# A change to a kernel

A Trainium2 kernel in raw Bass. Each change is traced through the code before it is run; then its result is given, and at the end why.

## The inputs

From the reference program:

~~~python
kernel_name = 'mk_cond_resid_d2_seqx_r8_35dda5'
~~~

The reference program's inputs, by name, type and shape:

~~~text
x: float32 [128, 32, 128]
cond_1024: float32 [128, 128]
L0_cond_gate_w: float32 [384, 4]
L0_cond_gate_b: float32 [4]
L0_cond_time_w: float32 [128, 8]
L0_cond_time_b: float32 [8]
L0_cond_ew1: float32 [4, 128, 512]
L0_cond_eb1: float32 [4, 512]
L0_cond_ew2: float32 [4, 512, 128]
L0_cond_eb2: float32 [4, 128]
L0_cond_sw1: float32 [128, 512]
L0_cond_sb1: float32 [512]
L0_cond_sw2: float32 [512, 128]
L0_cond_sb2: float32 [128]
L1_cond_router_W: float32 [256, 8]
L1_cond_router_bias: float32 [8]
L1_cond_w1: float32 [128, 256]
L1_cond_w3: float32 [128, 256]
L1_cond_w2: float32 [256, 128]
L1_cond_W1e: float32 [8, 128, 128]
L1_cond_W2e: float32 [8, 128, 128]
~~~

## The kernel

This version passes the check below. Parts that the changes do not touch are left out, as marked.

~~~python
from contextlib import ExitStack
import concourse.bass as bass
from concourse import mybir
ALU = mybir.AluOpType
ACT = mybir.ActivationFunctionType
AX = mybir.AxisListType.X
F32 = mybir.dt.float32
F32R = mybir.dt.float32r
BF16 = mybir.dt.bfloat16
P = 128
L = 32
LH = L // 3
# ... lines 13 to 15 left out
SH = E0
E1, HS1 = 8, 256
C1 = HS1 // P
TB = 4
BW = TB * P
HW = BW // 2
NB = L // TB
NBM = 2 * LH // TB
NBP = NB - NBM
BIG = 3.0e38
WHOLE = {e: [(e, 0, BW)] for e in (0, 1, 2, 3, SH)}
BOTH = [(1, 0, HW), (2, HW, BW)]
JOBS = {"mixed": [WHOLE[SH], WHOLE[0], WHOLE[3], BOTH],
        "proprio": [WHOLE[SH], WHOLE[0], WHOLE[1], WHOLE[2], WHOLE[3]]}
# ... lines 30 to 41 stand in the diff
N_L1W = O_W2E + E1 * P
L1_PIECES = ((0, O_W1E), (O_W1E, O_W2E), (O_W2E, N_L1W))
# ... lines 44 to 51 stand in the diff
            self.halves = step * 4 + 4 * start
            self.adds = step * 3 + 3 * start
        elif kind == "proprio":
            past = start - NBM
            self.pairs = step * 10 + (8 * NBM + 10 * past)
            self.halves = step * 5 + (4 * NBM + 5 * past)
            self.adds = step * 4 + (3 * NBM + 4 * past)
        else:
            self.pairs = step * L1_PAIRS + (L0_PAIRS + L1_PAIRS * start)
            self.shared = step * C1 + C1 * start
            self.routed = step * 4 + 4 * start
            self.chunks = step * E1 + E1 * start
        self.at = step * BW + start * BW
        self.columns = slice(self.at, self.at + BW) if isinstance(step, int) else bass.ds(self.at, BW)
    def shifted(self, by):
        at = self.at + by * BW
        return slice(at, at + BW) if isinstance(self.at, int) else bass.ds(at, BW)
def l0_last_adds(kind):
    return len(JOBS[kind]) - 1
def build(nc, x, cond, gate_w, gate_b, time_w, time_b, ew1, eb1, ew2, eb2, sw1, sb1, sw2, sb2,
          router_W, router_bias, w1, w3, w2, W1e, W2e, out):
    ctx = ExitStack()
    with ctx:
        def sb(name, shape, dt=F32):
            return ctx.enter_context(nc.sbuf_tensor("sb_" + name, shape, dt))
        def sem(name):
            return ctx.enter_context(nc.semaphore(name))
# ... lines 79 to 85 stand in the diff
        xhi, xlo = sb("xhi", [P, L * P], F32R), sb("xlo", [P, L * P], F32R)
        raw = sb("raw", [P, E0 + 1, 2 * H0])
        whi, wlo = sb("whi", [P, E0 + 1, 2 * H0], F32R), sb("wlo", [P, E0 + 1, 2 * H0], F32R)
        raw1 = raw[:, :, :].rearrange("p e n -> p (e n)")[:, 0:N_L1W]
        vhi, vlo = sb("vhi", [P, N_L1W], F32R), sb("vlo", [P, N_L1W], F32R)
        h = sb("h", [P, 2, 2, BW])
        hhi, hlo = sb("hhi", [P, 2, 2, BW], F32R), sb("hlo", [P, 2, 2, BW], F32R)
# ... lines 93 to 103 stand in the diff
        vrow = sb("vrow", [1, 20])
        gw = sb("gw", [P, 3, E0])
        tw = sb("tw", [P, 2 * E0])
        rw = sb("rw", [P, 2, E1])
        rsplit = sb("rsplit", [P, 2, E1], F32R)
# ... lines 109 to 116 left out
        rows = sb("rows", [P, 24])
# ... lines 118 to 121 left out
        wdiag = sb("wdiag", [E0, E0, P])
        wmask = sb("wmask", [E0, 3, P])
        wb = sb("wb", [P, E0, P])
# ... lines 125 to 141 stand in the diff
        w_hi_done = sem("w_hi_done")
        w_ready = sem("w_ready")
        v_hi_done, v_ready = sem("v_hi_done"), sem("v_ready")
# ... lines 145 to 150 left out
        part_ready = sem("part_ready")
        y_used = sem("y_used")
        part_weighted = sem("part_weighted")
        base_added = sem("base_added")
        adds_done = sem("adds_done")
# ... lines 156 to 162 stand in the diff
        bank_read = sem("bank_read")
        bT_turned, bT_ready = sem("bT_turned"), sem("bT_ready")
        c_tanh, c_turned, rows_mm, rows_ready = sem("c_tanh"), sem("c_turned"), sem("rows_mm"), sem("rows_ready")
        c_ready = sem("c_ready")
        silu_ready = sem("silu_ready")
        agg_ready, agg_turned, aggT_ready = sem("agg_ready"), sem("agg_turned"), sem("aggT_ready")
        logits0, shifted0, exp0 = sem("logits0"), sem("shifted0"), sem("exp0")
        wbe_ready, w_turned, wd_ready = sem("wbe_ready"), sem("w_turned"), sem("wd_ready")
# ... lines 171 to 186 stand in the diff
                src = (sw1, sw2)[layer - 1] if e == SH else (ew1, ew2)[layer - 1][e]
                if layer == 2:
                    src = src.rearrange("(c h) d -> h c d", c=C0)
                sp.dma_start(raw[:, e, W_COLUMNS[layer]], src).then_inc(w_in[e][layer - 1], 16)
            sp.dma_start(hw(xnat)[:, :, 0:TB, :], hw(x)[:, :, 0:TB, :]).then_inc(xnat_in[0], 16)
            sp.dma_start(cnat[:, :], cond).then_inc(c_in, 16)
# ... lines 193 to 195 left out
            sp.dma_start(hw(xnat)[:, :, TB:, :], hw(x)[:, :, TB:, :]).then_inc(xnat_in[1], 16)
            weights(0, 2)
            sp.dma_start(tw[:, :], time_w).then_inc(rows_in, 16)
            sp.dma_start(vrow[:, 4:12], time_b.rearrange("(a h) -> a h", a=1)).then_inc(rows_in, 16)
            sp.dma_start(rw[:, :, :], router_W.rearrange("(j p) e -> p j e", j=2)).then_inc(rows_in, 16)
            sp.dma_start(vrow[:, 12:20], router_bias.rearrange("(a h) -> a h", a=1)).then_inc(rows_in, 16)
# ... lines 202 to 208 left out
            sp.dma_start(staged, mixed(x, TB)).then_inc(x_in, 16)
            sp.wait_ge(w_ready, len(W_ORDER))
            for at, n, src in ((O_W1, HS1, w1), (O_W3, HS1, w3),
                               (O_W2, C1 * P, w2.rearrange("(c h) d -> h c d", c=C1)),
                               (O_W1E, E1 * P, W1e.rearrange("e c h -> c e h")),
                               (O_W2E, E1 * P, W2e.rearrange("e h d -> h e d"))):
                sp.dma_start(raw1[:, at:at + n], src).then_inc(v_in, 16)
            with sp.Fori(0, NBM - 3) as r:
                sp.wait_ge(x_turned, r + 3)
                sp.dma_start(staged, mixed(x, r * 2 + 6)).then_inc(x_in, 16)
# ... lines 219 to 232 stand in the diff
            pool.memset(warm[:, 0:1], 0.0).then_inc(warm_ready, 1)
            pool.memset(ident[:, :], 0.0).then_inc(consts, 1)
            pool.memset(mask3[:, :], 1.0).then_inc(consts, 1)
            pool.memset(ones[:, :], 1.0).then_inc(consts, 1)
            for e in range(E1):
                pool.memset(order[:, e:e + 1], float(E1 - e)).then_inc(consts, 1)
            pool.wait_ge(consts, 3 + E1)
            def diagonal(tile):
                return pool.affine_select(out=tile[:, :], in_=tile[:, :], compare_op=ALU.not_equal, fill=1.0,
                                          base=0, pattern=[[-1, P]], channel_multiplier=1)
            diagonal(ident).then_inc(consts, 1)
            pool.affine_select(out=mask3[:, 0:2], in_=mask3[:, 0:2], compare_op=ALU.not_equal, fill=0.0,
                               base=-2, pattern=[[1, 2]], channel_multiplier=1).then_inc(consts, 1)
            for dst, src in ((brow[16:20, :], sb1.rearrange("(c h) -> c h", c=C0)),
# ... lines 247 to 262 stand in the diff
                                   ALU.subtract).then_inc(x_ready, 1)
            def w_lo(n):
                e, columns = W_ORDER[n][0], W_COLUMNS[W_ORDER[n][1]]
                pool.wait_ge(w_hi_done, n + 1)
                pool.tensor_tensor(wlo[:, e, columns], raw[:, e, columns], whi[:, e, columns].bitcast(F32),
                                   ALU.subtract).then_inc(w_ready, 1)
            def v_lo(n):
                at, end = L1_PIECES[n]
                pool.wait_ge(v_hi_done, n + 1)
                pool.tensor_tensor(vlo[:, at:end], raw1[:, at:end], vhi[:, at:end].bitcast(F32),
                                   ALU.subtract).then_inc(v_ready, 1)
            def add_base(b):
                pool.wait_ge(y_used, b.index + 1)
                pool.wait_ge(wb_ready, 2)
                if b.first:
                    pool.wait_ge(adds_done, 2)
                if b.kind == "mixed":
                    other = base[:, 0:2, :].unsqueeze(2).to_broadcast([P, 2, 2, P])
                    own = acc[:, :].rearrange("p (a b c) -> p a b c", a=2, b=2)
                else:
                    other = base[:, 2, :].unsqueeze(1).to_broadcast([P, TB, P])
                    own = acc[:, :].rearrange("p (b c) -> p b c", b=TB)
                pool.tensor_tensor(own, own, other, ALU.add).then_inc(base_added, 1)
            def add_part(b, j):
                pool.wait_ge(part_ready, b.adds + j)
                if b.first:
                    pool.wait_ge(*((y_used, 1) if j == 1 else (adds_done, 1) if j == 2 else (base_added, 1)))
                elif j == 1:
# ... lines 291 to 301 stand in the diff
            def l0_block(b, next_x, hooks=None):
                if b.first:
                    x_lo(b, b.shifted(1), 2)
                    for j in (1, 2):
                        weight_part(b, j)
                        add_part(b, j)
                    add_base(b)
                    add_part(b, 3)
                    return
                for j in range(len(JOBS[b.kind])):
                    if j == 0:
                        add_base(b)
                    else:
                        add_part(b, j)
                    if j == 1 and next_x:
                        x_lo(b, b.shifted(1), b.index + 2)
                    if hooks:
                        hooks(j)
            steps = [0]
            def link(ins):
# ... lines 322 to 351 stand in the diff
                act.wait_ge(xT_done, number)
                act.activation(xhi[:, columns], xT[:, columns], ACT.Copy).then_inc(xhi_done, 1)
            def w_hi(n):
# ... lines 355 to 357 left out
                columns = W_COLUMNS[layer]
                act.activation(whi[:, e, columns], raw[:, e, columns], ACT.Copy).then_inc(w_hi_done, 1)
            def hidden_l0(b, p):
                buf = p % 2
                for j in range(2):
# ... lines 363 to 366 left out
                    for e, lo, hi in JOBS[b.kind][p // 2]:
                        last = act.activation(h[:, buf, j, lo:hi], z[:, 2 * buf + j, lo:hi],
# ... lines 369 to 375 left out
            def l0_block(b, next_x, hooks=None):
                for p in range(2 * len(JOBS[b.kind])):
                    hidden_l0(b, p)
                    if p == 4 and next_x:
                        x_hi(b.shifted(1), b.index + 2)
                    if hooks:
                        hooks(p)
# ... lines 383 to 389 left out
            def sixth_hooks(p):
                if p < 3:
                    at, end = L1_PIECES[p]
                    act.wait_ge(v_in, 16 * 5)
                    act.activation(vhi[:, at:end], raw1[:, at:end], ACT.Copy).then_inc(v_hi_done, 1)
                if p == 4:
                    exp_router(0, EARLY, 1)
# ... lines 397 to 405 stand in the diff
                    n = b.chunks + (2 * (p - 2) + j + 1 - (E1 if before else 0))
                    act.wait_ge(gated, n)
                    if j == 0:
                        act.wait_ge(mm2_done, b.pairs + (p - 1 - (L1_PAIRS if before else 0)))
                    act.activation(hhi[:, p % 2, j, :], h[:, p % 2, j, :], ACT.Copy).then_inc(ghi_done, 1)
            def copy_out(number):
                act.wait_ge(out_turned, number)
                if not (isinstance(number, int) and number == 1):
                    act.wait_ge(stored, (number - 1) * 32)
                act.activation(ostage, y[:, 1, :].rearrange("p (t d) -> p t d", t=TB),
                               ACT.Copy).then_inc(bank_read, 1)
# ... lines 417 to 420 left out
            def l1_block(b, hooks=None):
                for p in range(L1_PAIRS):
                    buf = p % 2
                    if p == 0 and not b.first:
                        gated_hi(b, L1_PAIRS - 1, True)
                    if p > 2:
                        gated_hi(b, p - 1, False)
                    act.wait_ge(split_done, b.pairs + (p - 1))
                    if p < C1:
                        act.wait_ge(z_ready, b.pairs * 2 + (2 * p + 1))
                        act.activation(h[:, buf, 0, :], z[:, 2 * buf, :], ACT.Tanh, scale=0.5).then_inc(h_ready, 1)
                    else:
                        act.wait_ge(z_ready, b.pairs * 2 + (2 * p + 2))
                        act.activation(h[:, buf, :, :], z[:, 2 * buf:2 * buf + 2, :], ACT.Gelu).then_inc(h_ready, 1)
                    if p == 1:
                        shared_chunk_hi(b, 0)
                        shared_chunk_hi(b, 1)
                    if p == 3 and not b.first:
# ... lines 439 to 448 stand in the diff
            act.activation(csig[:, 0, :], cnat[:, :], ACT.Tanh, scale=0.5).then_inc(c_tanh, 1)
            w_hi(0)
            x_hi(slice(0, BW), 1)
# ... lines 452 to 455 left out
            with act.Fori(0, NBM - 1) as r:
                l0_block(Block("mixed", 1, r), True)
            l0_block(Block("proprio", NBM), True)
            l0_block(Block("proprio", NBM + 1), True, sixth_hooks)
# ... lines 460 to 467 stand in the diff
            for k in range(PEELED):
                l1_block(Block("l1", k, first=k == 0), early_hooks(k))
            with act.Fori(0, NB - PEELED) as r:
                l1_block(Block("l1", PEELED, r))
# ... lines 472 to 474 left out
        def _(pe):
# ... lines 476 to 479 left out
            def turn_x(number, positions=None):
# ... lines 481 to 484 left out
                for t in range(TB):
                    src = xstage[:, t, :] if positions is None else xnat[:, positions[t], :]
                    last = pe.transpose(m[:, 0, t * P:(t + 1) * P], src, ident[:, :])
                last.then_inc(x_turned, 1)
            def first_layer_l0(b, p, by=0):
                buf = p % 2
# ... lines 491 to 494 left out
                for j in range(2):
                    c = 2 * (p % 2) + j
                    for e, lo, hi in JOBS[b.kind][p // 2]:
                        cols = bass.ds(b.at + lo, hi - lo)
                        last = three(z[:, 2 * buf + j, lo:hi], whi[:, e, c * P:(c + 1) * P],
                                     wlo[:, e, c * P:(c + 1) * P], xhi[:, cols], xlo[:, cols], True, True)
                    last.then_inc(z_ready, 1)
            def second_layer_l0(b, p):
                n_jobs = len(JOBS[b.kind])
                j0, buf = p // 2, p % 2
                bank = (n_jobs - 1 - j0) % 2
# ... lines 506 to 514 left out
                for j in range(2):
                    c = 2 * (p % 2) + j
                    for n, (e, lo, hi) in enumerate(segments):
                        at = H0 + c * P
                        last = three(y[:, bank, lo:hi], whi[:, e, at:at + P], wlo[:, e, at:at + P],
# ... lines 520 to 522 left out
            def l0_block(b, following, next_x, hooks=None):
                n = 2 * len(JOBS[b.kind])
                for p in range(n):
                    if b.first and p % 2 == 0 and p + 2 < n:
                        pe.wait_ge(w_ready, {0: 2, 2: 5, 4: 7}[p])
                    if p + 2 < n:
                        first_layer_l0(b, p + 2)
                    else:
                        following(p + 2 - n)
                    if b.first and p in (0, 2):
                        pe.wait_ge(w_ready, 3 if p == 0 else 4)
                    second_layer_l0(b, p)
                    if p == 1 and b.first:
                        pe.wait_ge(xT_done, 1)
                        turn_x(2, (2, 3, LH + 2, LH + 3))
                    elif p == 1 and next_x:
                        turn_x(b.index + 2)
                    if hooks:
                        hooks(p)
# ... lines 542 to 552 left out
            def gate_means():
                pe.wait_ge(rows_ready, 1)
                pe.wait_ge(agg_ready, 2)
                for j in range(3):
                    last = pe.transpose(m[:, 1, j * P:(j + 1) * P], agg[:, j, :], ident[:, :])
# ... lines 558 to 581 left out
            def route(block, dst, first):
                pe.wait_ge(x1_ready, 2 * (block + 1))
                for t in range(block * TB, (block + 1) * TB):
                    at = slice(t * P, (t + 1) * P)
                    to = (t - first) * 2 * E1
                    pe.matmul(dst[:, to:to + 2 * E1], xhi[:, at], rsplit[:, :, :].rearrange("p k e -> p (k e)"),
                              start=True, stop=False, skip_group_check=True)
# ... lines 589 to 600 stand in the diff
                    pe.wait_ge(r_ready, 2)
                if 2 <= p < 2 + NBM:
                    route(p - 2, m[:, 1, :], 0)
            def sixth_hooks(p):
                if p == 2:
# ... lines 606 to 622 stand in the diff
                    offsets = (O_W1 + p * P, O_W3 + p * P)
                else:
                    offsets = tuple(O_W1E + (2 * (p - 2) + j) * P for j in range(2))
# ... lines 626 to 638 stand in the diff
                    pe.wait_ge(v_ready, 3)
                if p == 0 and b.first:
                    pe.wait_ge(part_ready, L0_PARTS)
                elif p == 0:
                    pe.wait_ge(y_used, b.index + NB)
                pe.wait_ge(split_done, b.pairs + (p + 1))
                if p < 2:
                    at = O_W2 + p * P
                    last = three(y[:, 0, :], vhi[:, at:at + P], vlo[:, at:at + P],
                                 hhi[:, buf, 0, :], hlo[:, buf, 0, :], p == 0, False)
                else:
                    for j in range(2):
                        at = O_W2E + (2 * (p - 2) + j) * P
                        last = three(y[:, 0, :], vhi[:, at:at + P], vlo[:, at:at + P],
# ... lines 653 to 677 stand in the diff
                        second_layer_l1(b, p)
                    if p == 1 and not b.first:
                        turn_out(b.index)
                    if hooks:
                        hooks(p)
# ... lines 683 to 686 left out
            pe.wait_ge(consts, 5 + E1)
# ... lines 688 to 692 left out
            pe.wait_ge(w_ready, 1)
            first_layer_l0(b, 0)
            pe.wait_ge(b_in, 16 * 4)
            pe.transpose(y[:, 0, 0:21], brow[:, :], ident[0:21, 0:21]).then_inc(bT_turned, 1)
# ... lines 697 to 699 left out
            with pe.Fori(0, NBM - 1) as r:
                l0_block(Block("mixed", 1, r), lambda p: first_layer_l0(Block("mixed", 2, r), p), True)
            for k, hooks in ((NBM, fifth_hooks), (NBM + 1, sixth_hooks)):
                l0_block(Block("proprio", k), lambda p, k=k: first_layer_l0(Block("proprio", k + 1), p), True, hooks)
            l0_block(Block("proprio", NB - 1), lambda p: first_layer_l1(Block("l1", 0, first=True), p),
# ... lines 705 to 724 stand in the diff
        def _(dve):
            steps = [0]
            def link(ins):
                steps[0] += 1
                ins.then_inc(dve_step, 1)
                dve.wait_ge(dve_step, steps[0])
            def tt(out_, a, b_, op):
                return dve.tensor_tensor(out_, a, b_, op)
            def x_copy(columns, number):
                dve.wait_ge(x_turned, number)
                dve.tensor_copy(xT[:, columns], m[:, 0, :]).then_inc(xT_done, 1)
            def split_l0(b, p):
                buf = p % 2
                if p % 2 == 0:
                    dve.wait_ge(hi_act, b.halves + (p // 2 + 1))
                else:
# ... lines 741 to 743 left out
                    dve.tensor_copy(hhi[:, buf, :, :], h[:, buf, :, :]).then_inc(hi_dve, 1)
                    dve.wait_ge(hi_dve, b.halves + (p // 2 + 1))
                tt(hlo[:, buf, :, :], h[:, buf, :, :], hhi[:, buf, :, :].bitcast(F32),
                   ALU.subtract).then_inc(split_done, 1)
            def job_out(b, j, columns):
                n_jobs = len(JOBS[b.kind])
                bank = (n_jobs - 1 - j) % 2
                dve.wait_ge(mm2_done, b.pairs + (2 * j + 2))
                if j == 0:
                    if not b.first:
                        dve.wait_ge(x1_ready, b.index * 2)
# ... lines 755 to 764 stand in the diff
                    shape = dict(a=2, b=2)
                    src = y[:, bank, :].rearrange("p (a b c) -> p a b c", **shape)
                    dst = part[:, j % 2, :].rearrange("p (a b c) -> p a b c", **shape)
                else:
                    e = JOBS[b.kind][j][0][0]
                    weights = wb[:, e, :].unsqueeze(1).to_broadcast([P, TB, P])
                    src = y[:, bank, :].rearrange("p (b c) -> p b c", b=TB)
                    dst = part[:, j % 2, :].rearrange("p (b c) -> p b c", b=TB)
                tt(dst, src, weights, ALU.mult).then_inc(part_ready, 1)
            def close_l0(b, steps=(0, 1)):
                if 0 in steps:
                    dve.wait_ge(adds_done, b.adds + l0_last_adds(b.kind))
                    dve.tensor_copy(xhi[:, b.columns], acc[:, :]).then_inc(x1hi_done, 1)
                    dve.tensor_copy(xT[:, b.columns], acc[:, :]).then_inc(x1_ready, 1)
# ... lines 779 to 783 left out
            def l0_block(b, before, next_x, hooks=None):
                n_jobs = len(JOBS[b.kind])
                for p in range(2 * n_jobs):
                    split_l0(b, p)
                    if p == 3 and next_x:
                        x_copy(b.shifted(1), b.index + 2)
                    if before is not None and p == 0:
                        job_out(before, len(JOBS[before.kind]) - 1, before.columns)
                    if before is not None and p == 1:
                        close_l0(before)
                    if hooks:
                        hooks(p)
                    if p >= 2 and p % 2 == 0:
                        job_out(b, p // 2 - 1, b.columns)
# ... lines 798 to 802 left out
            def positions_sum(k):
                dve.wait_ge(xnat_in[k], 16)
                if k < 2:
                    src = hw(xnat)[:, :, 0:TB, :] if k == 0 else hw(xnat)[:, :, TB:, :]
# ... lines 807 to 862 left out
            def first_hooks(p):
                if p == 0:
# ... lines 865 to 867 left out
                    dve.tensor_copy(rows[:, :], m[:, 1, 384:408]).then_inc(rows_ready, 1)
# ... lines 869 to 876 left out
                if p == 6:
                    dve.tensor_copy(rsplit[:, 0, :], rw[:, 0, :]).then_inc(r_ready, 1)
                    dve.wait_ge(r_ready, 1)
                    tt(rsplit[:, 1, :], rw[:, 0, :], rsplit[:, 0, :].bitcast(F32), ALU.subtract).then_inc(r_ready, 1)
                if p == 7:
# ... lines 882 to 893 stand in the diff
                best, denom, inverse, over, half = (g1s[:, k, t0:t1] for k in range(5))
                def wide(v):
                    return v.unsqueeze(2).to_broadcast([P, t, E1])
                found = chosen if step < 4 else second
                if step == 0:
                    dve.wait_ge(exp1, number)
# ... lines 900 to 921 left out
                if step == 9:
                    link(dve.reciprocal(inverse, half))
                    link(tt(inverse, inverse, over, ALU.mult))
                    dve.tensor_scalar(half, over, -0.5, 0.5, ALU.mult, ALU.add).then_inc(gates_scaled, 1)
            def sixth_hooks(p):
                if p == 3:
                    logits_l1(0, EARLY, 1)
                if p >= 5:
                    choose_l1(p - 5, 0, EARLY, 1)
            def last_hooks(p):
                if p < 5:
# ... lines 933 to 942 stand in the diff
                    dve.wait_ge(ghi_done, b.chunks + (2 * (p - 2) + j + 1))
                    last = tt(hlo[:, buf, j, :], h[:, buf, j, :], hhi[:, buf, j, :].bitcast(F32), ALU.subtract)
                last.then_inc(split_done, 1)
            def gate_shared(b):
                for p in range(C1):
                    dve.wait_ge(h_ready, b.pairs + (p + 1))
                    dve.wait_ge(z_ready, b.pairs * 2 + (2 * p + 2))
                    dve.scalar_tensor_tensor(out=h[:, p, 1, :], in0=h[:, p, 0, :], scalar=1.0, in1=z[:, 2 * p, :],
                                             op0=ALU.add, op1=ALU.mult).then_inc(half_gated, 1)
                    dve.wait_ge(half_gated, b.shared + (p + 1))
                    dve.scalar_tensor_tensor(out=h[:, p, 0, :], in0=h[:, p, 1, :], scalar=0.5,
                                             in1=z[:, 2 * p + 1, :], op0=ALU.mult, op1=ALU.mult).then_inc(swiglu, 1)
                if not b.first:
                    close_l1(b.pairs, b.index, b.shifted(-1))
                for p in range(C1):
                    dve.wait_ge(shared_hi, b.shared + (p + 1))
                    tt(hlo[:, p, 0, :], h[:, p, 0, :], hhi[:, p, 0, :].bitcast(F32),
                       ALU.subtract).then_inc(split_done, 1)
# ... lines 961 to 967 stand in the diff
                gate_shared(b)
                if between:
                    between(0)
                for p in range(C1, L1_PAIRS):
                    gate_routed(b, p, between)
# ... lines 973 to 993 left out
            tt(xlo[:, 0:BW], xT[:, 0:BW], xhi[:, 0:BW].bitcast(F32), ALU.subtract).then_inc(x_ready, 1)
# ... lines 995 to 1000 left out
            l0_block(Block("proprio", NBM), Block("mixed", NBM - 1), True)
            l0_block(Block("proprio", NBM + 1), Block("proprio", NBM), True, sixth_hooks)
            l0_block(Block("proprio", NB - 1), Block("proprio", NB - 2), False, last_hooks)
            l1_block(Block("l1", 0, first=True), first_l1)
# ... lines 1005 to 1012 stand in the diff
_INS = ["x", "cond_1024"] + ["L0_cond_" + n for n in _L0] + ["L1_cond_" + n for n in _L1]
_OUTS = [((P, L, P), "float32")]
# ... lines 1015 to 1025 left out
    for i, (shape, dtype) in enumerate(_OUTS):
# ... lines 1027 to 1031 left out
~~~

## The check

Each version is built for the chip and then run in the instruction-level simulator with its race detector on. The run must end, and the outputs must be finite and agree with the reference within bounds. A version can fail by a data race, a semaphore race, a deadlock, NaN or inf, wrong values, a read of memory that it has not written, or a refusal by the build. The simulator fills memory that was never written with NaN and refuses most reads of bytes that still belong to an earlier tile.

## Change 1, to the kernel above

~~~diff
--- before.py
+++ after.py
@@ -30,12 +30,11 @@
 L0_PAIRS = 2 * (NBM * 4 + NBP * 5)
 RUN = 2 * TB
 RUNS = L // RUN
-TURNS = {0: 1, 1: 2, 3: 3}
-PEELED = max(TURNS) + 1
+LATE_TURN = 3
+PEELED = LATE_TURN + 1
 EARLY = L - RUN
 L0_PARTS = NBM * 3 + NBP * 4
 L1_PAIRS = C1 + E1 // 2
-SELECT = 3 * E1
 O_W1, O_W3, O_W2 = 0, HS1, 2 * HS1
 O_W1E = O_W2 + C1 * P
 O_W2E = O_W1E + E1 * P
@@ -44,8 +43,9 @@
 W_ORDER = ((SH, 1), (0, 1), (SH, 2), (0, 2), (3, 0), (1, 0), (2, 0))
 W_COLUMNS = {0: slice(0, 2 * H0), 1: slice(0, H0), 2: slice(H0, 2 * H0)}
 class Block:
-    def __init__(self, kind, start, step=0, first=False):
-        self.kind, self.first = kind, first
+    def __init__(self, kind, start, step=0, first=False, of_parity=None):
+        self.kind, self.first, self.parity = kind, first, start % 2
+        self.of_parity = start // 2 if of_parity is None else of_parity
         self.index = step + start
         if kind == "mixed":
             self.pairs = step * 8 + 8 * start
@@ -79,7 +79,6 @@
         z = ctx.enter_context(nc.psum_tensor("ps_z", [P, 4, BW], F32))
         y = ctx.enter_context(nc.psum_tensor("ps_y", [P, 2, BW], F32))
         m = ctx.enter_context(nc.psum_tensor("ps_m", [P, 2, BW], F32))
-        y16, m16 = y[:, :, :].bitcast(BF16), m[:, :, :].bitcast(BF16)
         xnat = sb("xnat", [P, L, P])
         xstage = sb("xstage", [P, TB, P])
         xT = sb("xT", [P, L * P])
@@ -93,11 +92,9 @@
         acc = sb("acc", [P, BW])
         part = sb("part", [P, 2, BW])
         ident = sb("ident", [P, P])
-        ident16 = sb("ident16", [P, P], BF16)
         ones = sb("ones", [E0, P])
         mask3 = sb("mask3", [E0, 3])
         order = sb("order", [P, E1])
-        select = sb("select", [SELECT, E1, P], BF16)
         brow = sb("brow", [21, P])
         bT = sb("bT", [P, 21])
         e2row = sb("e2row", [E0, P])
@@ -125,17 +122,19 @@
         base = sb("base", [P, 3, P])
         g1 = sb("g1", [P, 5, L, E1])
         g1s = sb("g1s", [P, 5, L])
-        gparts = sb("gparts", [P, L, 3, E1], BF16)
-        spare = xnat[:, :, :].rearrange("p l d -> p (l d)")
-        gT = spare[0:SELECT, 0:L * P // 2].bitcast(BF16)
-        x2T = spare[:, L * P // 2:L * P // 2 + BW]
-        ostage = spare[:, L * P // 2 + BW:L * P // 2 + 2 * BW].rearrange("p (t d) -> p t d", t=TB)
+        gates = sb("gates", [P, NB, E1, TB])
+        gT = sb("gT", [RUN * E1, RUNS, P])
+        raw_flat = raw[:, :, :].rearrange("p e n -> p (e n)")
+        wide_gates = [xnat[:, :, :].rearrange("p l d -> p (l d)"), raw_flat[:, 0:E1 * BW]]
+        x2T = raw_flat[:, E1 * BW:(E1 + 1) * BW]
+        ostage = raw_flat[:, (E1 + 1) * BW:(E1 + 2) * BW].rearrange("p (t d) -> p t d", t=TB)
+        gates_row = nc.dram_tensor("gates_row", [NB, E1 * BW], F32, kind="Internal").ap()
         x_in, rows_in, gates_in = sem("x_in"), sem("rows_in"), sem("gates_in")
         xnat_in = [sem(f"xnat_in{k}") for k in range(3)]
         c_in, b_in = sem("c_in"), sem("b_in")
         w_in = [[sem(f"w{k}_in{e}") for k in (1, 2)] for e in range(E0 + 1)]
         v_in = sem("v_in")
-        consts, late_consts, warm_ready = sem("consts"), sem("late_consts"), sem("warm_ready")
+        consts, warm_ready = sem("consts"), sem("warm_ready")
         x_turned = sem("x_turned")
         xhi_done, xT_done = sem("xhi_done"), sem("xT_done")
         x_ready = sem("x_ready")
@@ -156,7 +155,8 @@
         x1hi_done, x1_ready = sem("x1hi_done"), sem("x1_ready")
         half_gated, swiglu = sem("half_gated"), sem("swiglu")
         shared_hi = sem("shared_hi")
-        gb_ready = sem("gb_ready")
+        row_written = sem("row_written")
+        wide_in = [sem("wide_in_even"), sem("wide_in_odd")]
         gated = sem("gated")
         ghi_done = sem("ghi_done")
         out_turned, stored = sem("out_turned"), sem("stored")
@@ -171,16 +171,16 @@
         wb_mm, wb_ready = sem("wb_mm"), sem("wb_ready")
         logits1, logits1_ready, exp1 = sem("logits1"), sem("logits1_ready"), sem("exp1")
         gates_scaled = sem("gates_scaled")
-        gparts_ready, g_turned, gT_ready = sem("gparts_ready"), sem("g_turned"), sem("gT_ready")
+        gates_ready, g_turned, gT_ready = sem("gates_ready"), sem("g_turned"), sem("gT_ready")
         pool_step = sem("pool_step")
         dve_step = sem("dve_step")
         block = ctx.enter_context(nc.Block())
         def hw(tensor):
             return tensor[:, 0:2 * LH, :].rearrange("p (s l) d -> p s l d", s=2)
+        def part_of(b, j):
+            return x2T if b.first and j == 1 else part[:, j % 2, :]
         @block.sync
         def _(sp):
-            def two_positions(tensor, at):
-                return tensor[:, bass.ds(at, 2), :]
             def mixed(tensor, at):
                 return hw(tensor)[:, :, bass.ds(at, TB // 2), :]
             def weights(e, layer):
@@ -219,14 +219,29 @@
             with sp.Fori(0, NBP) as r:
                 sp.wait_ge(x_turned, r + NBM)
                 sp.dma_start(xstage[:, :, :], x[:, bass.ds(r * TB + 2 * LH, TB), :]).then_inc(x_in, 16)
-            def store(first, second, copied):
-                sp.wait_ge(bank_read, copied + 1)
-                sp.dma_start(two_positions(out, first), ostage[:, 0:2, :]).then_inc(stored, 16)
-                sp.dma_start(two_positions(out, second), ostage[:, 2:4, :]).then_inc(stored, 16)
-            with sp.Fori(0, NBM) as r:
-                store(r * 2, r * 2 + LH, r + 1)
-            with sp.Fori(0, NBP) as r:
-                store(r * 4 + 2 * LH, r * 4 + (2 * LH + 2), r + (NBM + 1))
+            def write_gates(k0, k1, number):
+                sp.wait_ge(gT_ready, number)
+                rows = gates_row.rearrange("b (r s) -> (b r) s", s=P).rearrange("(k r) s -> r k s", k=RUNS)
+                sp.dma_start(rows[:, k0:k1, :], gT[:, k0:k1, :]).then_inc(row_written, 16)
+                sp.wait_ge(row_written, 16 * number)
+            def spread_gates(n):
+                row = gates_row[n:n + 1, :].to_broadcast([P, E1 * BW])
+                sp.dma_start(wide_gates[n % 2], row).then_inc(wide_in[n % 2], 16)
+            def store(n):
+                sp.wait_ge(bank_read, n + 1)
+                for half, at in ((0, n * 2), (2, n * 2 + LH)) if n < NBM else ((0, n * TB), (2, n * TB + 2)):
+                    sp.dma_start(out[:, at:at + 2, :], ostage[:, half:half + 2, :]).then_inc(stored, 16)
+            sp.wait_ge(v_ready, len(L1_PIECES))
+            write_gates(0, RUNS - 1, 1)
+            spread_gates(0)
+            spread_gates(1)
+            for n in range(NB):
+                if n + 2 < NB:
+                    sp.wait_ge(gated, E1 * (n + 1))
+                    if n + 2 == EARLY // TB:
+                        write_gates(RUNS - 1, RUNS, 2)
+                    spread_gates(n + 2)
+                store(n)
             sp.wait_ge(stored, 32 * NB)
         @block.gpsimd
         def _(pool):
@@ -247,16 +262,6 @@
                              (brow[0:16, :], eb1.rearrange("e (c h) -> (e c) h", c=C0)),
                              (brow[20:21, :], sb2.rearrange("(a h) -> a h", a=1)), (e2row[:, :], eb2)):
                 pool.dma_start(dst, src).then_inc(b_in, 16)
-            def l1_constants():
-                pool.memset(ident16[:, :], 0.0).then_inc(late_consts, 1)
-                pool.memset(select[:, :, :], 0.0).then_inc(late_consts, 1)
-                pool.wait_ge(late_consts, 2)
-                diagonal(ident16).then_inc(late_consts, 1)
-                for k in range(3):
-                    pool.wait_ge(late_consts, 3 + k)
-                    pool.affine_select(out=select[:, :, :], in_=select[:, :, :], compare_op=ALU.not_equal,
-                                       fill=1.0, base=-E1 * k, pattern=[[-1, E1], [0, P]],
-                                       channel_multiplier=1).then_inc(late_consts, 1)
             def x_lo(b, columns, number):
                 pool.wait_ge(xhi_done, number)
                 pool.tensor_tensor(xlo[:, columns], xT[:, columns], xhi[:, columns].bitcast(F32),
@@ -291,11 +296,11 @@
                     pool.wait_ge(base_added, b.index + 1)
                 else:
                     pool.wait_ge(adds_done, b.adds + (j - 1))
-                pool.tensor_tensor(acc[:, :], acc[:, :], part[:, j % 2, :], ALU.add).then_inc(adds_done, 1)
+                pool.tensor_tensor(acc[:, :], acc[:, :], part_of(b, j), ALU.add).then_inc(adds_done, 1)
             def weight_part(b, j):
                 pool.wait_ge(part_ready, j)
                 pool.wait_ge(wb_ready, 1)
-                own = part[:, j % 2, :].rearrange("p (b c) -> p b c", b=TB)
+                own = part_of(b, j).rearrange("p (b c) -> p b c", b=TB)
                 weights = wb[:, JOBS[b.kind][j][0][0], :].unsqueeze(1).to_broadcast([P, TB, P])
                 pool.tensor_tensor(own, own, weights, ALU.mult).then_inc(part_weighted, 1)
                 pool.wait_ge(part_weighted, j)
@@ -322,30 +327,25 @@
                 steps[0] += 1
                 ins.then_inc(pool_step, 1)
                 pool.wait_ge(pool_step, steps[0])
-            def finish_gates(run):
-                at = slice(run * RUN, (run + 1) * RUN)
+            def finish_gates(n0, n1, number):
+                at, shape = slice(n0 * TB, n1 * TB), [P, (n1 - n0) * TB, E1]
                 work, chosen, low = (g1[:, k, at, :] for k in (2, 3, 4))
-                inverse, half = (g1s[:, k, at].unsqueeze(2).to_broadcast([P, RUN, E1]) for k in (2, 4))
-                pool.wait_ge(gates_scaled, 1 if run < RUNS - 1 else 2)
+                inverse, half = (g1s[:, k, at].unsqueeze(2).to_broadcast(shape) for k in (2, 4))
+                pool.wait_ge(gates_scaled, number)
                 link(pool.tensor_tensor(work, work, inverse, ALU.mult))
                 link(pool.tensor_tensor(low, chosen, half, ALU.mult))
-                link(pool.tensor_tensor(work, work, low, ALU.add))
-                link(pool.tensor_copy(gparts[:, at, 0, :], work))
-                link(pool.tensor_tensor(low, work, gparts[:, at, 0, :], ALU.subtract))
-                link(pool.tensor_copy(gparts[:, at, 1, :], low))
-                link(pool.tensor_tensor(work, low, gparts[:, at, 1, :], ALU.subtract))
-                pool.tensor_copy(gparts[:, at, 2, :], work).then_inc(gparts_ready, 1)
+                pool.tensor_tensor(gates[:, n0:n1, :, :].rearrange("p b e t -> p b t e"),
+                                   work.rearrange("p (b t) e -> p b t e", t=TB),
+                                   low.rearrange("p (b t) e -> p b t e", t=TB), ALU.add).then_inc(gates_ready, 1)
             for n in range(len(W_ORDER)):
                 w_lo(n)
-            l1_constants()
             l0_block(Block("mixed", 0, first=True), True)
             with pool.Fori(0, NBM - 1) as r:
                 l0_block(Block("mixed", 1, r), True)
             l0_block(Block("proprio", NBM), True)
             l0_block(Block("proprio", NBM + 1), True, lambda j: v_lo(j - 1) if 1 <= j <= 3 else None)
-            l0_block(Block("proprio", NB - 1), False, lambda j: finish_gates(0) if j == 2 else None)
-            for run in range(1, RUNS):
-                finish_gates(run)
+            l0_block(Block("proprio", NB - 1), False, lambda j: finish_gates(0, EARLY // TB, 1) if j == 2 else None)
+            finish_gates(EARLY // TB, NB, 2)
         @block.scalar
         def _(act):
             def x_hi(columns, number):
@@ -397,9 +397,9 @@
             def last_hooks(p):
                 if p == 9:
                     act.activation(warm[:, 1:2], warm[:, 0:1], ACT.Gelu)
-                    turned_gates(0)
+                    turned_gates(0, RUNS - 1, 1)
             def exp_router(t0, t1, number):
-                act.wait_ge(*((logits1_ready, 1) if number == 1 else (bank_read, 1)))
+                act.wait_ge(logits1_ready, number)
                 act.activation(g1[:, 1, t0:t1, :], g1[:, 0, t0:t1, :], ACT.Exp, scale=-1.0).then_inc(exp1, 1)
             def gated_hi(b, p, before):
                 for j in range(2):
@@ -439,10 +439,10 @@
                         copy_out(b.index)
                     if hooks:
                         hooks(p)
-            def turned_gates(k):
-                act.wait_ge(g_turned, k + 1)
-                src = m16[0:SELECT, 0, :] if k == 0 else y16[0:SELECT, 1, :]
-                act.activation(gT[:, k * RUN * P:(k + 1) * RUN * P], src, ACT.Copy).then_inc(gT_ready, 1)
+            def turned_gates(k0, k1, number):
+                act.wait_ge(g_turned, number)
+                src = m[0:RUN * E1, 0, 0:(k1 - k0) * P].rearrange("p (k s) -> p k s", s=P)
+                act.activation(gT[:, k0:k1, :], src, ACT.Copy).then_inc(gT_ready, 1)
             act.wait_ge(warm_ready, 1)
             act.activation(warm[:, 1:2], warm[:, 0:1], ACT.Gelu_apprx_tanh)
             act.wait_ge(c_in, 16)
@@ -460,8 +460,8 @@
             l0_block(Block("proprio", NB - 1), False, last_hooks)
             def early_hooks(k):
                 def hooks(p):
-                    if p == L1_PAIRS - 1 and k in TURNS:
-                        turned_gates(TURNS[k])
+                    if p == L1_PAIRS - 1 and k == LATE_TURN:
+                        turned_gates(RUNS - 1, RUNS, 2)
                     if k == 1 and p == 5:
                         exp_router(EARLY, L, 2)
                 return hooks
@@ -589,12 +589,11 @@
                     last = pe.matmul(dst[:, to:to + E1], xlo[:, at], rsplit[:, 0, :],
                                      start=False, stop=True, skip_group_check=True)
                 return last
-            def turn_gates(k):
-                dst = m16[0:SELECT, 0, :] if k == 0 else y16[0:SELECT, 1, :]
-                pe.wait_ge(gparts_ready, k + 1)
-                for t in range(RUN):
-                    last = pe.transpose(dst[:, t * P:(t + 1) * P],
-                                        gparts[:, k * RUN + t, :, :].rearrange("p k e -> p (k e)"), ident16[:, :])
+            def turn_gates(k0, k1, number):
+                pe.wait_ge(gates_ready, number)
+                for k in range(k0, k1):
+                    last = pe.transpose(m[0:RUN * E1, 0, (k - k0) * P:(k - k0 + 1) * P],
+                                        gates[:, 2 * k:2 * k + 2, :, :].rearrange("p b e t -> p (b e t)"), ident[:, :])
                 last.then_inc(g_turned, 1)
             def fifth_hooks(p):
                 if p == 2:
@@ -606,17 +605,14 @@
                     route(NBM, m[:, 1, :], 0).then_inc(logits1, 1)
             def last_hooks(p):
                 if p == 8:
-                    pe.wait_ge(late_consts, 6)
                     pe.wait_ge(xT_done, NB)
-                    turn_gates(0)
-            def first_layer_l1(b, p, gates=None):
+                    turn_gates(0, RUNS - 1, 1)
+            def first_layer_l1(b, p):
                 buf = p % 2
                 if p in (2, 3):
                     pe.wait_ge(swiglu, b.shared + (p - 1))
                 else:
                     pe.wait_ge(h_ready, b.pairs + (p - 1))
-                if gates and not (gates[0].first and gates[1] == 2):
-                    pe.wait_ge(gated, gates[0].chunks + 2 * (gates[1] - 2))
                 if b.first and p in (0, 2):
                     pe.wait_ge(v_ready, 1 if p == 0 else 2)
                 if p < 2:
@@ -626,13 +622,6 @@
                 for j, at in enumerate(offsets):
                     three(z[:, 2 * buf + j, :], vhi[:, at:at + P], vlo[:, at:at + P],
                           xhi[:, b.columns], xlo[:, b.columns], True, True).then_inc(z_ready, 1)
-                    if gates and j == 0:
-                        gates_out(*gates)
-            def gates_out(b, p):
-                for j in range(2):
-                    last = pe.matmul(m[:, j, :], select[:, 2 * (p - 2) + j, :], gT[:, b.columns],
-                                     start=True, stop=True)
-                last.then_inc(gb_ready, 1)
             def second_layer_l1(b, p):
                 buf = p % 2
                 if p == 2 and b.first:
@@ -653,25 +642,18 @@
                                      hhi[:, buf, j, :], hlo[:, buf, j, :], False, p == L1_PAIRS - 1 and j == 1)
                 last.then_inc(mm2_done, 1)
             def turn_out(number):
-                turned = [run for k, run in TURNS.items() if not isinstance(number, int) or k < number]
-                pe.wait_ge(gT_ready, max(turned) + 1)
                 pe.wait_ge(y_used, number + NB)
-                pe.wait_ge(bank_read, number)
+                if not (isinstance(number, int) and number == 1):
+                    pe.wait_ge(bank_read, number - 1)
                 for t in range(TB):
                     last = pe.transpose(y[:, 1, t * P:(t + 1) * P], x2T[:, t * P:(t + 1) * P], ident[:, :])
                 last.then_inc(out_turned, 1)
             def l1_block(b, following=None, hooks=None):
                 for p in range(L1_PAIRS):
-                    if b.first and p == 1:
-                        pe.wait_ge(gT_ready, 1)
-                    gates = (b, p + 1) if 2 <= p + 1 < L1_PAIRS else None
                     if p + 2 < L1_PAIRS:
-                        first_layer_l1(b, p + 2, gates)
+                        first_layer_l1(b, p + 2)
                     elif following:
-                        following(p + 2 - L1_PAIRS, gates)
-                    elif gates:
-                        pe.wait_ge(gated, b.chunks + 2 * (p - 1))
-                        gates_out(*gates)
+                        following(p + 2 - L1_PAIRS)
                     if p == 1:
                         second_layer_l1(b, 0)
                     if p > 0:
@@ -705,20 +687,17 @@
                      False, last_hooks)
             def early_hooks(k):
                 def hooks(p):
-                    if p == 3 and k in TURNS:
-                        if k:
-                            pe.wait_ge(bank_read, k + 1)
-                        turn_gates(TURNS[k])
                     if k == 0 and p == 5:
-                        pe.wait_ge(gT_ready, 2)
-                        route(NB - 2, y[:, 1, :], EARLY)
-                        route(NB - 1, y[:, 1, :], EARLY).then_inc(logits1, 1)
+                        route(NB - 2, m[:, 1, :], EARLY)
+                        route(NB - 1, m[:, 1, :], EARLY).then_inc(logits1, 1)
+                    if k == LATE_TURN and p == 3:
+                        turn_gates(RUNS - 1, RUNS, 2)
                 return hooks
             for k in range(PEELED):
                 l1_block(Block("l1", k, first=k == 0),
-                         lambda p, g, k=k: first_layer_l1(Block("l1", k + 1), p, g), early_hooks(k))
+                         lambda p, k=k: first_layer_l1(Block("l1", k + 1), p), early_hooks(k))
             with pe.Fori(0, NB - 1 - PEELED) as r:
-                l1_block(Block("l1", PEELED, r), lambda p, g: first_layer_l1(Block("l1", PEELED + 1, r), p, g))
+                l1_block(Block("l1", PEELED, r), lambda p: first_layer_l1(Block("l1", PEELED + 1, r), p))
             l1_block(Block("l1", NB - 1))
             turn_out(NB)
         @block.vector
@@ -755,10 +734,11 @@
                     tt(acc[:, :], y[:, bank, :], xT[:, columns], ALU.add).then_inc(y_used, 1)
                     return
                 if b.first and j < 3:
-                    dve.tensor_copy(part[:, j % 2, :], y[:, bank, :]).then_inc(part_ready, 1)
+                    dve.wait_ge(w_ready, 3)
+                    dve.tensor_copy(part_of(b, j), y[:, bank, :]).then_inc(part_ready, 1)
                     return
                 dve.wait_ge(wb_ready, 2)
-                if j >= 3:
+                if j >= 3 and not b.first:
                     dve.wait_ge(adds_done, b.adds + (j - 2))
                 if JOBS[b.kind][j] is BOTH:
                     weights = wb[:, 1:3, :].unsqueeze(2).to_broadcast([P, 2, 2, P])
@@ -882,12 +862,11 @@
                     spread_l0()
             def logits_l1(t0, t1, number):
                 t = t1 - t0
-                bank = m[:, 1, :] if number == 1 else y[:, 1, :]
-                parts = bank[:, 0:t * 2 * E1].rearrange("p (t k e) -> p t k e", k=2, e=E1)
+                parts = m[:, 1, 0:t * 2 * E1].rearrange("p (t k e) -> p t k e", k=2, e=E1)
                 value, work = g1[:, 0, t0:t1, :], g1[:, 2, t0:t1, :]
                 dve.wait_ge(logits1, number)
                 link(tt(work, parts[:, :, 0, :], rows[:, 8:16].unsqueeze(1).to_broadcast([P, t, E1]), ALU.add))
-                tt(value, work, parts[:, :, 1, :], ALU.add).then_inc(logits1_ready if number == 1 else bank_read, 1)
+                tt(value, work, parts[:, :, 1, :], ALU.add).then_inc(logits1_ready, 1)
             def choose_l1(step, t0, t1, number):
                 t = t1 - t0
                 value, score, work, chosen, second = (g1[:, k, t0:t1, :] for k in range(5))
@@ -933,10 +912,13 @@
                     choose_l1(p + 5, 0, EARLY, 1)
             def gate_routed(b, p, between=None):
                 buf = p % 2
-                dve.wait_ge(gb_ready, b.routed + (p - 1))
+                if p == 2:
+                    dve.wait_ge(wide_in[b.parity], b.of_parity * 16 + 16)
                 dve.wait_ge(h_ready, b.pairs + (p + 1))
                 for j in range(2):
-                    tt(h[:, buf, j, :], h[:, buf, j, :], m[:, j, :], ALU.mult).then_inc(gated, 1)
+                    e = 2 * (p - 2) + j
+                    tt(h[:, buf, j, :], h[:, buf, j, :], wide_gates[b.parity][:, e * BW:(e + 1) * BW],
+                       ALU.mult).then_inc(gated, 1)
                 if between:
                     between(p)
                 for j in range(2):
@@ -961,7 +943,7 @@
             def close_l1(pairs, number, columns):
                 dve.wait_ge(mm2_done, pairs)
                 if not (isinstance(number, int) and number == 1):
-                    dve.wait_ge(bank_read, number)
+                    dve.wait_ge(bank_read, number - 1)
                 dve.scalar_tensor_tensor(out=x2T, in0=y[:, 0, :], scalar=1.0 / 3.0, in1=xT[:, columns],
                                          op0=ALU.mult, op1=ALU.add).then_inc(y_used, 1)
             def l1_block(b, between=None):
@@ -1005,8 +987,9 @@
             l1_block(Block("l1", 1), second_l1)
             l1_block(Block("l1", 2), lambda p: choose_last(p, 2))
             l1_block(Block("l1", 3), lambda p: choose_last(p, 3))
-            with dve.Fori(0, NB - 4) as r:
-                l1_block(Block("l1", 4, r))
+            with dve.Fori(0, (NB - 4) // 2) as r:
+                l1_block(Block("l1", 4, r * 2, of_parity=r + 2))
+                l1_block(Block("l1", 5, r * 2, of_parity=r + 2))
             close_l1(L0_PAIRS + L1_PAIRS * NB, NB, slice((NB - 1) * BW, NB * BW))
 _L0 = ["gate_w", "gate_b", "time_w", "time_b", "ew1", "eb1", "ew2", "eb2", "sw1", "sb1", "sw2", "sb2"]
 _L1 = ["router_W", "router_bias", "w1", "w3", "w2", "W1e", "W2e"]
~~~

### Trace

1. Hunks in order.
   - Constants: `TURNS` and `SELECT` go; `LATE_TURN = 3`, so `PEELED` stays 4.
   - `Block` gains `parity` and `of_parity`.
   - The bf16 PSUM views, `ident16`, `select` and `gparts` go.
   - `gates`, `gT` and the DRAM tensor `gates_row` arrive. `wide_gates` is laid over xnat and raw; `x2T` and `ostage` move into raw.
   - Semaphores `row_written`, `wide_in` and `gates_ready` arrive; `gb_ready` and `late_consts` go.
   - `part_of` sends job 1 of the first block to `x2T`.
   - SP writes gates to DRAM, broadcasts them and stores.
   - Pool: `finish_gates` is rewritten and `l1_constants` removed.
   - ACT: `exp_router` and `turned_gates`.
   - PE: `turn_gates` to m bank 0, late `route` to m bank 1, `gates_out` removed, `turn_out` waits changed.
   - DVE: `job_out`, `logits_l1`, `gate_routed`, `close_l1`, and an L1 loop by twos.

2. Sizes. LH=10, NB=8, NBM=5, NBP=3, EARLY=24, RUNS=4, L1_PAIRS=6. `brow` has 16+4+1 rows, which gives C0=4 and H0=512. raw holds 5*1024=5120 floats per partition. `wide_gates[1]` is 0:4096, `x2T` 4096:4608, `ostage` 4608:5120, an exact fit. xnat holds 32*128=4096, exactly `E1 * BW`. SBUF growth: added 1024 (gates) + 2048 (gT) bytes; removed 256+2048+1536. The total falls.

3. Does `x2T` overwrite live weights in the first block? Floats 4096:4608 are expert 4 (SH), columns 0:512, the `(SH, 1)` weights, entry 0 of `W_ORDER`. DVE has `dve.wait_ge(w_ready, 3)` before the copy. w_ready 1 already means pool finished its `w_lo(0)` read, which followed `w_hi_done` 1, so ACT's read is over too. PE needs w_ready 3 before second layer p=0, so the wait adds no cycle. The later raw1 load covers 0:2816 only.

4. Job 3 of the first block loses its adds_done wait. Job 1 uses `x2T`, job 2 part[0], job 3 part[1], whose first write this is. Pool's `weight_part` and `add_part` follow `part_of` too. The next block's job 0 waits x1_ready, which follows adds_done for the whole previous block. Closed.

5. Who still reads the memory under `wide_gates`? SP waits `v_ready` 3 after having waited `w_ready` 7, so all raw readers are finished. For xnat, PE's transposes and DVE's position sums precede the router result. SP waits gT_ready 1, fed by ACT, from g_turned, from gates_ready, from gates_scaled after the L0 gating. The position sums feed the L0 gate, which feeds acc and then the router, so the reads lie upstream in the data.

6. Layout. `gates[:, 2k:2k+2]` flattened as (b e t) gives 64 columns; transposed, row (b%2)*32+e*4+t. DRAM "(b r) s" with s=128 gives 32 rows per block; k=4 leaves r=64, the same index. Block n's row therefore has e*512+t*128+s, and DVE slices `e * BW`. Correct. All transposes are fp32 into fp32 PSUM: 3*128=384 columns early, 128 late, within one bank. Pool's output [P,6,4,8] has strides 32,1,4: three free dims, as many as `add_base` uses. Pool touches no PSUM. Its `work` and `low` products are both linked before the add.

7. Does the broadcast handshake hold? Spreads 0 and 1 go after row_written 16. Iteration n=0 waits gated 8, then spread 2 overwrites even memory, whose eight readers have finished. DVE waits: n=0 even 16, n=1 odd 16, n=2 even 32, n=3 odd 32. In the loop, r=0: starts 4 and 5 with `of_parity` 2, wait 48; r=1: blocks 6 and 7 with 3, wait 64. Each parity has four spreads, 64 in all. At most one spread per semaphore is in flight, which satisfies the Trainium skill's DMA page on one semaphore per slot. `gate_routed` waits at p==2, before the first use.

8. Late gates. n=4 gives n+2=6=EARLY//TB: gated 40, then gT_ready 2, a write of k=3 (blocks 6,7), row_written 32, spread 6. Earlier spreads read only rows 0..5, so neither unwritten DRAM nor a conflicting write occurs. gT k=3 is separate storage from 0..2.

9. Can SP deadlock? Iteration n's store waits bank_read n+1, from `copy_out(n+1)` in ACT block n+1 at p=3. That needs `turn_out(n+1)` at PE p=1 and `close_l1` after DVE's shared gating; spread n+1 was issued an iteration earlier (or before the loop). Block n+2's spread precedes store(n). PE at block 3, p=3 stops for gates_ready 2; first layer p=5 and second layer p=3 are issued before it, so DVE and ACT can run up to pair 5's Gelu and gated multiplies. The `choose_last` lines are left out, but the old PE hook waited at the same place with pair-5 gates still unissued, a stricter position. No cycle.

10. bank_read used to count one logits read as well; that increment now goes to logits1_ready 2, which `exp_router` number 2 awaits. Recount: copy_out(1) makes it 1, store(0) waits 1. `turn_out(2)` waits 1, `close_l1` number 2 waits 1: the earlier x2T transpose and the ostage copy are over. Last: `turn_out(8)` waits 7, store(7) waits 8, stored reaches 256. ACT waits stored 32*(number-1) before overwriting ostage. Closed at both ends.

11. m bank 1: does late `route` overwrite the early logits? DVE's `logits_l1` number 1 precedes gates_scaled 1, then gates_ready 1, which PE awaited in `last_hooks`. m bank 0: early turn waits xT_done 8. The late turn overwrites ACT's source after `gT_ready` 1 lost its PE waits. ACT's copy still leads through gT_ready to SP, row_written, wide_in, DVE, and split_done to PE, long before block 3 p=3. Late logits read bank 1 while the turn uses bank 0, so no collision.

12. y bank 1 at `turn_out(1)`: y_used 9 puts DVE past all L0 job reads. Removed gb_ready waits: does hlo reuse lean on them? ACT's `gated_hi` waits mm2_done b.pairs+p-1 before the ghi_done that DVE needs, so pair p-2 has been consumed. z reuse stays on h_ready and swiglu. Store addresses: n=5 gives 20 and 22, n=7 gives 28 and 30; n<5 gives n*2 and n*2+10. Correct.

13. Weighing: no failing count or missing edge was found. The riskiest new access is the broadcast into memory shared with xnat and raw; `sp.wait_ge(v_ready, len(L1_PIECES))`, the gT_ready wait, and `sp.wait_ge(gated, E1 * (n + 1))` close it. Some risk remains in left-out hooks and in builder acceptance of the DRAM broadcast. The forecast is a pass.

Verdict before the run: it passes the check (chance of passing: 85 in 100).

### Result

The version passed the check.

## Why change 1 passed

A near version failed with a semaphore race:

~~~text
SemaphoreRace: DVE (I-3039) waits for semaphore $147 wide_in >= 16, which can be met by SP (I-121) (incremented it to 16) and also by SP (I-122) (incremented it to 32): on hardware the wait may pass after either.
~~~

From that version to this one:

~~~diff
--- before.py
+++ after.py
@@ -44,6 +44,7 @@
 W_COLUMNS = {0: slice(0, 2 * H0), 1: slice(0, H0), 2: slice(H0, 2 * H0)}
 class Block:
-    def __init__(self, kind, start, step=0, first=False):
+    def __init__(self, kind, start, step=0, first=False, of_parity=None):
         self.kind, self.first, self.parity = kind, first, start % 2
+        self.of_parity = start // 2 if of_parity is None else of_parity
         self.index = step + start
         if kind == "mixed":
@@ -156,5 +157,5 @@
         shared_hi = sem("shared_hi")
         row_written = sem("row_written")
-        wide_in = sem("wide_in")
+        wide_in = [sem("wide_in_even"), sem("wide_in_odd")]
         gated = sem("gated")
         ghi_done = sem("ghi_done")
@@ -226,5 +227,5 @@
             def spread_gates(n):
                 row = gates_row[n:n + 1, :].to_broadcast([P, E1 * BW])
-                sp.dma_start(wide_gates[n % 2], row).then_inc(wide_in, 16)
+                sp.dma_start(wide_gates[n % 2], row).then_inc(wide_in[n % 2], 16)
             def store(n):
                 sp.wait_ge(bank_read, n + 1)
@@ -913,5 +914,5 @@
                 buf = p % 2
                 if p == 2:
-                    dve.wait_ge(wide_in, b.index * 16 + 16)
+                    dve.wait_ge(wide_in[b.parity], b.of_parity * 16 + 16)
                 dve.wait_ge(h_ready, b.pairs + (p + 1))
                 for j in range(2):
@@ -988,6 +989,6 @@
             l1_block(Block("l1", 3), lambda p: choose_last(p, 3))
             with dve.Fori(0, (NB - 4) // 2) as r:
-                l1_block(Block("l1", 4, r * 2))
-                l1_block(Block("l1", 5, r * 2))
+                l1_block(Block("l1", 4, r * 2, of_parity=r + 2))
+                l1_block(Block("l1", 5, r * 2, of_parity=r + 2))
             close_l1(L0_PAIRS + L1_PAIRS * NB, NB, slice((NB - 1) * BW, NB * BW))
 _L0 = ["gate_w", "gate_b", "time_w", "time_b", "ew1", "eb1", "ew2", "eb2", "sw1", "sb1", "sw2", "sb2"]
~~~

The riskiest place is the pair of broadcasts issued back to back: `spread_gates(0)` and `spread_gates(1)`. In the near version both raise the single `wide_in`. The message names exactly that: DVE waits for 16, which SP I-121 or I-122 can meet. These are likely spreads 0 and 1, and the wait is likely block 0's.

The rule is in the message and in the Trainium skill's DMA page. Two DMAs in flight on one semaphore can fill the count together, so 16 does not prove that the first one landed. DVE could then multiply by `wide_gates[0]` before its gates arrive.

Here `wide_in[n % 2]` gives each buffer its own semaphore, and DVE waits `wide_in[b.parity]` for `b.of_parity * 16 + 16`: 16, 32, 48 and 64 on each parity. The next spread of one parity is issued only after `sp.wait_ge(gated, E1 * (n + 1))`. Block n's eight gated multiplies follow its own wait, so at most one spread per semaphore is in flight. In the DVE loop `of_parity=r + 2` gives 2 and 3, which matches blocks 4 to 7. The same gated wait protects the buffer from being overwritten while it is read.

On a chip. No chip run of this version is shown, and a pass in the simulator leaves that open.

The trace in hindsight. The forecast was right. Step 7 decided it: four spreads per parity, waits of 16 to 64, at most one in flight on each semaphore. That is the edge the near version lacked. The result settles the doubts left in step 13: the build accepts the DRAM broadcast, and the left-out hooks bring no failure in the simulator. Step 5 rested partly on left-out lines for the position sums and the L0 gate, and step 9 on the left-out `choose_last`.

To carry over. When a kernel prefetches into two buffers by DMA with both in flight at once, and the consumer waits for one of them alone, check that each in-flight buffer has its own completion semaphore, and that the consumer's wait counts only that buffer's transfers, also inside runtime loops.
